# A change to a kernel

A Trainium2 kernel in raw Bass. Each change is traced through the code before it is run; then its result is given, and at the end why.

## The inputs

From the reference program:

~~~python
kernel_name = 'mk_xattn_ffn_d1_seqx_r8_b8fdf1'
~~~

The reference program's inputs, by name, type and shape:

~~~text
x: float32 [64, 64, 128]
ctx_1024: float32 [64, 64, 128]
L0_xattn_Wq: float32 [128, 128]
L0_xattn_bq: float32 [128]
L0_xattn_Wkv: float32 [256, 128]
L0_xattn_bkv: float32 [256]
L0_xattn_q_gamma: float32 [8]
L0_xattn_k_gamma: float32 [8]
L0_ffn_w1: float32 [128, 512]
L0_ffn_b1: float32 [512]
L0_ffn_w2: float32 [512, 128]
L0_ffn_b2: float32 [128]
~~~

## The kernel

This version passes the check below. Parts that the changes do not touch are left out, as marked.

~~~python
from contextlib import ExitStack
import numpy as np
import concourse.bass as bass
from concourse import mybir
F32 = mybir.dt.float32
F16 = mybir.dt.float16
I32 = mybir.dt.int32
ALU = mybir.AluOpType
ACT = mybir.ActivationFunctionType
AX = mybir.AxisListType
P = 128
BATCH, SEQ, DIM = 64, 64, 128
TOKENS = BATCH * SEQ
HEADS, DH = 16, 8
FF = 512
TILES = TOKENS // P
STEPS = TILES // 2
PAIRS = HEADS // 2
ROWS = 32
KT = HEADS * ROWS // P
SIDE = 2 * HEADS * ROWS
K_BASE = SIDE + ROWS
VW = 16
VB = 5
GT = 4
GROUPS = TILES // GT
GTOK = GT * P
CH = FF // P
UNITS = 2
# ... lines 30 to 32 left out
RC = 4 * HEADS + 4
LN_EPS = 1e-5
# ... lines 35 to 38 left out
def xattn_ffn(nc, x_d, ctx_d, wq_d, bq_d, wkv_d, bkv_d, gq_d, gk_d, w1_d, b1_d, w2_d, b2_d, out_d):
    x_tok = x_d.rearrange("b n d -> (b n) d").rearrange("(t p) d -> p t d", p=P)
    c_tok = ctx_d.rearrange("b n d -> (b n) d").rearrange("(t p) d -> p t d", p=P)
# ... lines 42 to 47 stand in the diff
        return not isinstance(n, int) or 0 <= n < count
    ctx = ExitStack()
    with ctx:
        def sb(name, shape, dt=F32):
            return ctx.enter_context(nc.sbuf_tensor(name, shape, dt))
        def ps(name, shape, dt=F32):
            return ctx.enter_context(nc.psum_tensor(name, shape, dt))
        ident = sb("ident", [P, P])
        ident16 = sb("ident16", [P, P], F16)
        pick16 = sb("pick16", [P, P], F16)
        minus_half = sb("minus_half", [P, 4])
        rms_eps = sb("rms_eps", [P, 1])
# ... lines 60 to 64 left out
        wq_c = sb("wq_c", [P, DIM])
        wkv_raw = sb("wkv_raw", [P, 2, DIM])
        wqT = sb("wqT", [P, DIM])
        wqgT = sb("wqgT", [P, DIM])
# ... lines 69 to 74 stand in the diff
        gqk = sb("gqk", [P, DH])
        w1 = sb("w1", [P, FF])
        w1_last = sb("w1_last", [P, FF])
        w2 = sb("w2", [P, CH, DIM])
        B_K, B_2, B_END = 0, DIM, 2 * DIM
        BR = 96
        b_rows = sb("b_rows", [BR, B_END])
        b_rest = sb("b_rest", [BR, B_END])
        b_parts = sb("b_parts", [P, B_END], F16)
        one_row = sb("one_row", [1, P])
        x_all = sb("x_all", [P, TOKENS])
        c_in = [sb(f"c_in{k}", [P, 2, DIM]) for k in range(2)]
        stats = [sb(f"stats{k}", [P, 4, 3]) for k in range(2)]
        stats_guard = sb("stats_guard", [P, 6])
        moments = sb("moments", [P, 1, 2])
        var_eps = sb("var_eps", [P, 4])
        rstd = [sb(f"rstd{k}", [P, 4]) for k in range(2)]
        xn2_all = sb("xn2_all", [P, TOKENS])
        xn = sb("xn", [P, 2, DIM])
        xcT = sb("xcT", [P, 2, 2, P])
        qk_sq = sb("qk_sq", [P, 2, 2, DIM])
        ms = sb("ms", [P, RC])
        ms_ln = sb("ms_ln", [P, RC])
        rms_inv = sb("rms_inv", [P, RC])
        qk_hat = sb("qk_hat", [P, 2, 2, DIM])
        parts = [sb(f"parts{k}", [P, 2 * K_BASE + 32], F16) for k in range(2)]
        def side(buf, which):
            return parts[buf][:, K_BASE * which:K_BASE * which + SIDE]
        def slot(buf, which, n):
            return side(buf, which).rearrange("p (g s d) -> p g s d", s=4, d=DH)[:, :, n, :]
# ... lines 105 to 109 left out
        partsT = [sb(f"partsT{buf}", [P, 2, 2, KT, P], F16) for buf in range(2)]
# ... lines 111 to 114 left out
        den_inv = sb("den_inv", [P, 2 * HEADS])
# ... lines 116 to 118 left out
        minus_max = sb("minus_max", [P, TILES * HEADS], F16)
        row_max = sb("row_max", [P, 4, KT])
# ... lines 121 to 126 stand in the diff
        frac = [sb(f"frac{u}", [P, UW], I32) for u in range(UNITS)]
        g_lo = [sb(f"g_lo{k}", [P, UW]) for k in range(3)]
        y_raw = [sb(f"y_raw{u}", [P, UW]) for u in range(UNITS)]
        act_q = [sb(f"act_q{u}", [P, UW // GTOK, GTOK]) for u in range(UNITS)]
        banks_p = ps("banks_p", [P, 2048])
        bank_in = banks_p[:, 0:512]
        bank_x = banks_p[:, 512:1024]
        bank_qk = banks_p[:, 1024:1536]
        bank_o = banks_p[:, 1536:2048]
        g_hi = banks_p[:, 512:1536]
        qg_k = banks_p[:, 768:1792].rearrange("p (w r) -> p w r", w=2)[:, :, 0:2 * DIM]
        bank_turn = bank_o.bitcast(F16)
# ... lines 139 to 152 stand in the diff
            actq0_used ff_proj ffr_ready y_ready y_stored tail_sum tail_act tail_proj tail_rounded tail_ready""".split()
        S = {n: ctx.enter_context(nc.semaphore(n)) for n in names}
        def wait(eng, name, value):
            if not isinstance(value, int) or value > 0:
                eng.wait_ge(S[name], value)
        def wait_alone(eng, name, value):
            wait(eng, name, value)
            if not isinstance(value, int):
# ... lines 161 to 166 stand in the diff
            with eng.If(bits > SAFE_BITS):
                if before is not None:
# ... lines 169 to 171 left out
                eng.wait_ge(S["g_done"], TILES + 1)
        def tok(step_or_group, tile, tiles_per):
            return bass.ds((step_or_group * tiles_per + tile) * P, P)
        @block.sync
        def _(sp):
            def load_x(s):
                wait(sp, "x_loaded", s * 16)
                sp.dma_start(x_all[:, bass.ds(s * 2 * P, 2 * P)].rearrange("p (t d) -> p t d", t=2),
                             x_tok[:, bass.ds(s * 2, 2), :]).then_inc(S["x_loaded"], 16)
            def load_c(s, par):
                wait(sp, "c_loaded", s * 16)
# ... lines 183 to 191 stand in the diff
            sp.dma_start(b_rows[:, B_2:B_END], b2_d.unsqueeze(0).to_broadcast([BR, DIM])).then_inc(S["b2_loaded"], 16)
            load_x(2)
            load_x(3)
            def guard(t):
                sp.wait_ge(S["g_done"], t + 1)
                sp.dma_start(x_guard[:], x_tok[:, t, :]).then_inc(S["g_loaded"], 16)
                sp.dma_start(c_guard[:], c_tok[:, t, :]).then_inc(S["g_loaded"], 16)
            def turn_parts(s):
                sp.wait_ge(S["hi_ready"], s + 1)
                sp.wait_ge(S["shift_ready"], s + 1)
                sp.wait_ge(S["lo_ready"], s + 1)
                wait(sp, "scores_ready", 4 * (s - 1))
# ... lines 204 to 211 stand in the diff
                if runs(s + 4, STEPS):
                    load_x(s + 4)
                if s == 3:
                    sp.dma_start(w1[:], w1_d).then_inc(S["ffw_loaded"], 16)
                if s == 4:
                    sp.dma_start(w1_last[:], w1_d[DIM - 1:DIM, :].to_broadcast([P, FF])).then_inc(S["ffw_loaded"], 16)
# ... lines 218 to 234 left out
        def _(pool):
# ... lines 236 to 238 left out
            g.affine_select(out=ident[:], in_=ident[:], compare_op=ALU.not_equal, fill=1.0, base=0,
                            pattern=[[-1, P]], channel_multiplier=1).then_inc(S["identity_ready"], 1)
            g.memset(minus_half[:], -0.5).then_inc(S["consts_set"], 1)
            pool.wait_ge(S["consts_set"], 1)
            for k in range(2):
                g.memset(v_blk[k][:], 0.0).then_inc(S["v_cleared"], 1)
            pool.wait_ge(S["v_cleared"], 2)
            pool.wait_ge(S["v_template"], 3)
# ... lines 247 to 254 stand in the diff
                st, rs = stats[i % 2], rstd[i % 2]
                if first:
# ... lines 257 to 285 stand in the diff
                wait(pool, f"parts_t{s % 2}", 32 * (s // 2))
                g.tensor_copy(slot(s % 2, 0, 3)[:, :, 0].rearrange("p (t k i) -> p t k i", t=2, i=4),
                              minus_max[:, s * 2 * HEADS:(s + 1) * 2 * HEADS].rearrange("p (t i k) -> p t k i", t=2, i=4)).then_inc(S["shift_ready"], 1)
            def lows(s):
                wait(pool, "hi_ready", s + 1)
                wait(pool, f"parts_t{s % 2}", 32 * (s // 2))
                g.tensor_tensor(low_slot[s % 2], qk_hat[:].rearrange("p w t (h d) -> p w (t h) d", d=DH), high_slots[s % 2][:, :, :, 0, :],
                                ALU.subtract).then_inc(S["lo_ready"], 1)
            def residual(s):
                wait(pool, "attn_ready", s + 1)
                xs = x_all[:, bass.ds(s * 2 * P, 2 * P)]
                g.tensor_tensor(xs, xs, attn[:], ALU.add).then_inc(S["x1_ready"], 1)
# ... lines 298 to 303 stand in the diff
                if runs(i - 3, STEPS) and i >= STEPS - 2:
                    residual(i - 3)
# ... lines 306 to 325 stand in the diff
                wait(pool, "slope_done", n + 1)
                if gr + 1 < GROUPS:
# ... lines 328 to 330 left out
                g.tensor_tensor(y_raw[u][:], g_lo[n % 3][:], y_raw[u][:], ALU.add).then_inc(S[f"gelu{u}_done"], 1)
            step(STEPS + 1)
            for gr in range(GROUPS - 1):
                f_interpolate(gr, 0)
                if gr == 0:
                    step(STEPS + 2)
                f_interpolate(gr, 1)
            f_interpolate(GROUPS - 1, 0)
        @block.scalar
        def _(act):
# ... lines 341 to 347 stand in the diff
                    act.wait_ge(S["v_template"], 3)
                a.activation(v_blk[k][:].rearrange("p b q h e -> p (b q) (h e)"),
                             v_blank[:].unsqueeze(1).to_broadcast([P, 4 * PAIRS, 2 * VW]), ACT.Copy).then_inc(S["v_blanked"], 1)
            def copy_in(s):
                wait(act, "in_t", s + 1)
                wait(act, "v_proj", s)
                a.activation(xcT[:].rearrange("p a t n -> p (a t n)"), bank_in, ACT.Copy).then_inc(S["in_t_copied"], 1)
            def square(s):
                wait(act, "qk_proj", s + 1)
                wait(act, "ms_ready", s)
                a.activation(qk_sq[:].rearrange("p w t d -> p (w t d)"), bank_qk, ACT.Square).then_inc(S["qk_squared"], 1)
            def rms(s):
                wait(act, "ms_ready", s + 1)
                cols = 4 * HEADS
                if with_rms(s - 2):
                    cols = RC if s >= 5 else RC - 2
                    wait(act, "ln_var", s + 2)
                a.activation(ms_ln[:, 0:cols], ms[:, 0:cols], ACT.Ln, bias=rms_eps[:], scale=1.0 / DH).then_inc(S["ms_logged"], 1)
# ... lines 366 to 372 stand in the diff
                wait(act, "pv_done", s + 1)
                wait(act, "out_back", s)
                a.activation(outT[:].rearrange("p t g n -> p (t g n)"), bank_o, ACT.Copy).then_inc(S["outT_copied"], 1)
# ... lines 376 to 379 left out
            def step(i):
                if runs(i - 1, STEPS):
                    exps(i - 1, 0)
                    exps(i - 1, 1)
                if runs(i + 2, STEPS):
                    copy_in(i + 2)
                if runs(i - 1, STEPS):
                    exps(i - 1, 2)
                if runs(i - 2, STEPS):
                    copy_outT(i - 2)
                if runs(i - 1, STEPS):
                    exps(i - 1, 3)
                if runs(i + 2, STEPS):
# ... lines 393 to 418 stand in the diff
                wait(act, "h_proj", UNITS * (gr - 1))
                a.activation(x2T[gr % 2][:], bank_in, ACT.Copy, scale=FIX).then_inc(S["x2_t_copied"], 1)
# ... lines 421 to 440 left out
            def unit(stage, n):
                if n < UNITS * GROUPS:
                    stage(n // UNITS, n % UNITS)
# ... lines 444 to 480 left out
        def _(dve):
# ... lines 482 to 499 left out
            for buf in range(2):
                v.memset(slot(buf, 1, 3)[:, :, 0], 1.0).then_inc(S["parts_zeroed"], 1)
            dve.wait_ge(S["pick_set"], 1)
            for part in range(3):
                v.memset(pick16[32 * part:32 * part + 1, :], 1.0).then_inc(S["consts_ready"], 1)
            v.memset(minus_max[:], 0.0).then_inc(S["g_done"], 1)
            def by_token(s):
# ... lines 507 to 518 stand in the diff
                v.tensor_reduce(ms[:, 0:4 * HEADS], qk_sq[:].rearrange("p w t (h d) -> p (w t h) d", d=DH), AX.X, ALU.add).then_inc(S["ms_ready"], 1)
            def normalise(s):
                wait(dve, "rms_ready", s + 1)
# ... lines 522 to 527 left out
            def highs(s):
                wait(dve, "qk_normed", s + 1)
                wait(dve, f"parts_t{s % 2}", 32 * (s // 2))
                hat = qk_hat[:].rearrange("p w t (h d) -> p w (t h) d", d=DH)
                v.tensor_copy(high_slots[s % 2], hat.unsqueeze(3).to_broadcast([P, 2, 2 * HEADS, 2, DH])).then_inc(S["hi_ready"], 1)
            def bias_v(s):
# ... lines 534 to 539 left out
                for half in range(2):
                    rows = slice(64 * half, 64 * half + 64)
# ... lines 542 to 545 left out
            def heads_out(s):
# ... lines 547 to 551 left out
                v.tensor_tensor(attn[:].rearrange("p (c d) -> p c d", d=DH), o[:, :, 0:DH],
                                den_inv[:].unsqueeze(2).to_broadcast([P, 2 * HEADS, DH]), ALU.mult).then_inc(S["attn_ready"], 1)
            def step(i):
                if runs(i + 1, STEPS):
                    normalise(i + 1)
                    highs(i + 1)
                if runs(i - 3, STEPS):
# ... lines 559 to 578 stand in the diff
            for gg in range(2):
                v.tensor_copy(wqT[:].rearrange("p (g f i d) -> p g i f d", g=2, f=2, d=DH)[:, gg],
                              bank_x[:, 64 * gg:64 * gg + 64].rearrange("p (i f d) -> p i f d", f=2, d=DH)).then_inc(S["wq_ready"], 1)
            done = 8
            def setup(instruction, then=True):
                nonlocal done
# ... lines 585 to 605 left out
            v.tensor_reduce(bound_sq[:], gqk_sq[:], AX.X, ALU.max).then_inc(S["bound_sq_ready"], 1)
# ... lines 607 to 613 left out
            for half in range(2):
                rows = slice(64 * half, 64 * half + 64)
                for gg in range(2):
                    setup(v.tensor_copy(bv_rep[rows, :, gg, :], kv[rows, 8 * gg + half:8 * gg + 8:2, :, 1]), then=False)
            dve.wait_ge(S["bk_ready"], 2)
            dve.wait_ge(S["setup_dve"], done)
            def guard(t):
                dve.wait_ge(S["g_loaded"], 2 * 16 * t + 32)
# ... lines 622 to 638 stand in the diff
                                    banks_s[j][:].rearrange("p (i k n) -> p i k n", i=2, n=64)[:, :, 0:KT, :],
                                    AX.X, ALU.max).then_inc(S["g_max"], 1)
                dve.wait_ge(S["g_max"], 2 * t + 2)
                v.tensor_scalar(minus_max[:, bass.ds(t * HEADS, HEADS)], row_max[:].rearrange("p i k -> p (i k)"),
                                -1.0, LOWEST_SHIFT, ALU.mult, ALU.max).then_inc(S["g_done"], 1)
# ... lines 644 to 651 left out
            for stage in range(2, 5):
                bias_parts(slice(0, B_END), stage, "b_ready")
            for i in range(1, STEPS - 2):
                step(i)
                if i == 7:
                    dve.wait_ge(S["ffw_loaded"], 16 * 3)
                    v.tensor_tensor(w1[:], w1[:], w1_last[:], ALU.subtract).then_inc(S["ffn_ready"], 1)
# ... lines 659 to 664 stand in the diff
            def f_segment(gr, u):
                n = UNITS * gr + u
# ... lines 667 to 690 left out
            def f_out(gr):
                wait(dve, "ffr_ready", gr + 1)
                xs = x_all[:, gr * GTOK:(gr + 1) * GTOK]
                v.scalar_tensor_tensor(xs, bank_o, ROUND / FIX, xs, ALU.subtract, ALU.add).then_inc(S["y_ready"], 1)
            def group(gr):
                f_rise(gr, 0)
                f_slope(gr, 0)
                if gr >= 1:
# ... lines 699 to 704 stand in the diff
                if gr == 0:
                    heads_out(STEPS - 1)
# ... lines 707 to 713 left out
                    ln2_statistics(STEPS - 1)
            round_first(0)
# ... lines 716 to 730 stand in the diff
            lo = g_lo[(UNITS * GROUPS - 1) % 3]
            dve.wait_ge(S["slope_done"], UNITS * GROUPS)
            dve.wait_ge(S["ff_proj"], last)
            for c in range(2):
                cols = slice(GTOK * c, GTOK * c + GTOK)
                v.tensor_tensor(y_raw[1][:, cols], lo[:, cols], y_raw[1][:, cols], ALU.add).then_inc(S["tail_sum"], 1)
# ... lines 737 to 741 left out
            for half in range(2):
                dve.wait_ge(S["tail_rounded"], half + 1)
                xs = x_all[:, last * GTOK + 2 * DIM * half:last * GTOK + 2 * DIM * half + 2 * DIM]
                v.scalar_tensor_tensor(xs, banks_s[0][:, GTOK * half:GTOK * half + 2 * DIM], ROUND / FIX, xs,
                                       ALU.subtract, ALU.add).then_inc(S["tail_ready"], 1)
        @block.tensor
        def _(pe):
            t_ = nc.tensor
            pe.wait_ge(S["identity_ready"], 1)
# ... lines 751 to 765 stand in the diff
            def transpose_in(s):
                wait(pe, "c_loaded", (s + 1) * 16)
                wait(pe, "in_t_copied", s)
# ... lines 769 to 799 stand in the diff
                    for half in range(2):
                        w = wvT[:, half, :, :, :].rearrange("p i g d -> p (i g d)")
                        last = t_.matmul(bank_x[64 * half:64 * half + 64, 64 * b:64 * b + 64],
                                         xcT[:, 1, b // 2, 64 * (b % 2):64 * (b % 2) + 64], w, start=True, stop=True)
                last.then_inc(S["v_proj"], 1)
            def scores(s, t):
                wait(pe, f"parts_t{s % 2}", 32 * (s // 2 + 1))
                for i in range(4):
                    if t == 0:
                        wait(pe, "probs_ready", 4 * s + i - 3)
                    rg = slice(ROWS * i, ROWS * i + ROWS)
                    for k in range(KT):
                        half, gg = k % 2, k // 2
                        for b in range(2):
                            cols, c0 = slice(64 * b, 64 * b + 64), (2 * t + gg) * P + 64 * b
                            last = t_.matmul(bank_s(i)[64 * half:64 * half + 64, c0:c0 + 64],
# ... lines 816 to 819 left out
            def times_v(s, t):
# ... lines 821 to 824 left out
                for gg in range(2):
                    for b in range(2):
                        for i in range(4):
                            c0 = (2 * t + gg) * P + 64 * b
                            last = t_.matmul(bank_o[ROWS * i:ROWS * i + ROWS, c0:c0 + 64],
# ... lines 830 to 834 left out
            def out_back(s):
                wait(pe, "outT_copied", s + 1)
                for a in range(4):
                    last = t_.transpose(bank_o[:, P * a:P * a + P], outT[:, a // 2, a % 2, :], ident[:])
                last.then_inc(S["out_back"], 1)
            def step(i):
                for t in range(2):
                    if runs(i - 1, STEPS):
                        scores(i - 1, t)
                if runs(i + 2, STEPS):
                    transpose_in(i + 2)
                for t in range(2):
                    if runs(i - 2, STEPS):
                        times_v(i - 2, t)
                if runs(i + 2, STEPS):
# ... lines 850 to 876 stand in the diff
                    rg = slice(ROWS * i, ROWS * i + ROWS)
# ... lines 878 to 888 stand in the diff
                if gr == 0:
                    pe.wait_ge(S["in_t_copied"], STEPS)
                wait(pe, "x2_t_copied", gr)
                for t in range(GT):
                    last = t_.transpose(bank_in[:, P * t:P * t + P], xn2_all[:, (GT * gr + t) * P:(GT * gr + t + 1) * P], ident[:])
                last.then_inc(S["x2_t"], 1)
            def hidden(gr, u):
# ... lines 896 to 898 left out
                for c in range(CH // UNITS):
                    f0 = P * (CH // UNITS * u + c)
                    last = t_.matmul(banks_s[u][:, GTOK * c:GTOK * (c + 1)], w1[:, f0:f0 + P], x2T[gr % 2][:], start=True, stop=True)
                last.then_inc(S["h_proj"], 1)
            def down(gr, u):
# ... lines 904 to 910 left out
                for t in range(GT):
                    out = bank_o[:, DIM * t:DIM * t + DIM]
                    for c in range(CH // UNITS):
                        last = t_.matmul(out, act_q[u][:, c, P * t:P * t + P], w2[:, CH // UNITS * u + c, :],
# ... lines 915 to 1002 left out
~~~

## The check

Each version is built for the chip and then run in the instruction-level simulator with its race detector on. The run must end, and the outputs must be finite and agree with the reference within bounds. A version can fail by a data race, a semaphore race, a deadlock, NaN or inf, wrong values, a read of memory that it has not written, or a refusal by the build. The simulator fills memory that was never written with NaN and refuses most reads of bytes that still belong to an earlier tile. The race detector takes semaphore waits and drains, with what follows from them, as order. Queue order serves between TensorE's matmuls and transposes, except in the row-tile case below; on another engine it does not order a compute instruction's write after an earlier compute instruction's read, whatever the distance. It also counts as data races, when nothing orders them, two engines on one PSUM bank and 32-partition quadrant, reads included; two matmuls from different row tiles of one tiling mode into one bank and quadrant; and two Pool instructions in which different Q7 cores both read or both write the same 16 partitions, the cores being counted from each operand's start partition. A wait on an engine's compute instruction covers its earlier compute instructions. Most reads of SBUF or PSUM bytes last written under another tensor's name are refused, padding included.

## Change 1, to the kernel above

~~~diff
--- before.py
+++ after.py
@@ -42,6 +42,8 @@
     out_tok = out_d.rearrange("b n d -> (b n) d").rearrange("(t p) d -> p t d", p=P)
     wkv_v = wkv_d.rearrange("(c p) i -> p c i", p=P)
     w2_v = w2_d.rearrange("(c p) d -> p c d", p=P)
+    def powers(i):
+        return i + 4 if i < 1 else i + 4 - (STEPS - 3)
     def with_rms(i):
         return 1 <= i <= STEPS - 3
     def runs(n, count):
@@ -69,6 +71,8 @@
         wkT = sb("wkT", [P, HEADS, DH])
         wvT = sb("wvT", [P, 2, 4, 2, DH])
         bkv_rep = sb("bkv_rep", [P, 2 * DIM])
+        bkv_row = sb("bkv_row", [1, 2 * DIM])
+        bk_row = sb("bk_row", [1, DIM])
         bv_rep = sb("bv_rep", [P, 4, 2, DH])
         gq_rep = sb("gq_rep", [P, DH])
         gk_rep = sb("gk_rep", [P, DH])
@@ -121,6 +125,16 @@
         x_guard = sb("x_guard", [P, DIM])
         c_guard = sb("c_guard", [P, DIM])
         xn_guard = sb("xn_guard", [P, 1, DIM])
+        g_var_eps = sb("g_var_eps", [P, 1])
+        g_rstd = sb("g_rstd", [P, 1])
+        g_xcT = sb("g_xcT", [P, 2, P])
+        g_sq = sb("g_sq", [P, 2, DIM])
+        g_ms = sb("g_ms", [P, 2 * HEADS])
+        g_ms_ln = sb("g_ms_ln", [P, 2 * HEADS])
+        g_rms_inv = sb("g_rms_inv", [P, 2 * HEADS])
+        g_hat = sb("g_hat", [P, 2, DIM])
+        g_parts = sb("g_parts", [P, 2, SIDE // 2], F16)
+        g_partsT = sb("g_partsT", [P, 2, KT, P], F16)
         x2T = [sb(f"x2T{k}", [P, GTOK]) for k in range(2)]
         hz = [sb(f"hz{u}", [P, UW]) for u in range(UNITS)]
         seg0 = [sb(f"seg0{u}", [P, UW]) for u in range(UNITS)]
@@ -139,14 +153,17 @@
         banks_s = [ps(f"banks_s{t}", [P, 1024]) for t in range(2)]
         def bank_s(i):
             return banks_s[i // 2][:, 512 * (i % 2):512 * (i % 2 + 1)]
-        names = """wq_loaded wkv_loaded bq_loaded gammas_loaded bkv_loaded b2_loaded ffw_loaded b1_loaded identity_set identity_ready consts_set consts_ready
-            pick_set one_set b_zeroed v_template v_cleared v_ones v_blanked parts_zeroed parts_cleared wq_centred wq_transposed wkv_transposed wq_ready wqg_ready w_ready setup_dve
-            gqk_ready bk_ready b_ready ffn_ready
-            x_loaded c_loaded c_free ln_stats ln_var ln_rstd xn_ready
+        g_in = bank_s(0)[:, 256:512]
+        g_q = bank_s(1)[:, 256:384]
+        g_qk = bank_s(2)[:, 256:512]
+        names = """wq_loaded wkv_loaded bq_loaded gammas_loaded bkv_row_loaded bkv_loaded b2_loaded ffw_loaded b1_loaded identity_set identity_ready consts_set consts_ready
+            pick_set one_set b_zeroed v_template v_cleared v_ones v_blanked parts_zeroed g_cleared wq_centred wq_transposed wkv_transposed wq_ready wqg_ready w_ready w_ready_act setup_dve
+            gqk_ready bk_row_ready bk_ready b_ready ffn_ready
+            x_loaded c_loaded c_free ln_stats ln_var ln_rstd xn_centred xn_first xn_ready
             in_t in_t_copied qk_proj qk_squared ms_ready ms_logged rms_ready qk_normed
             hi_ready shift_ready lo_ready parts_t0 parts_t1 scores_ready probs_ready v_proj v_evac
             pv_done outT_copied out_back den_ready attn_ready x1_ready
-            bound_sq_ready g_done g_loaded g_stats g_moments g_var g_rstd g_xn g_in_t g_in_copied
+            bound_sq_ready g_done g_loaded g_stats g_moments g_var g_rstd g_centred g_xn g_in_t g_in_copied
             g_qk g_squared g_ms g_logged g_rms g_normed  g_high g_parts_t g_parts_copied g_scores g_max
             ln2_stats xn2_ready x2_t x2_t_copied hz_first h_proj hz_ready
             seg_ready frac_ready glo_ready ghi_ready rise_ready slope_done gelu0_done gelu1_done actq0_ready actq1_ready
@@ -161,6 +178,8 @@
                 eng.nop(nofuse=True)
         block = ctx.enter_context(nc.Block())
         SAFE_BITS = int(np.float32((SAFE_SCORE / DH) ** 2).view(np.int32))
+        def kvT(gg):
+            return (bank_qk, bank_o)[gg][:, 0:DIM].rearrange("p (h d e) -> p h d e", d=DH, e=2)
         def guarded(eng, tile_stages, before=None):
             eng.wait_ge(S["bound_sq_ready"], 1)
             bits = eng.value_load(bound_sq[0:1, 0:1].bitcast(I32))
@@ -183,9 +202,9 @@
                 wait(sp, "c_free", s * 16 if not isinstance(s, int) or s > 1 else 0)
                 sp.dma_start(c_in[par][:], c_tok[:, bass.ds(s * 2, 2), :]).then_inc(S["c_loaded"], 16)
             load_x(0)
+            sp.dma_start(wq_c[:, DIM - 1:DIM], bq_d.unsqueeze(1)).then_inc(S["bq_loaded"], 16)
             load_c(0, 0)
-            for dst, src in ((gq_rep[:], gq_d), (gk_rep[:], gk_d)):
-                sp.dma_start(dst, src.unsqueeze(0).to_broadcast([P, DH])).then_inc(S["gammas_loaded"], 16)
+            sp.dma_start(bkv_row[:], bkv_d.unsqueeze(0)).then_inc(S["bkv_row_loaded"], 16)
             sp.dma_start(bkv_rep[:], bkv_d.unsqueeze(0).to_broadcast([P, 2 * DIM])).then_inc(S["bkv_loaded"], 16)
             load_x(1)
             load_c(1, 1)
@@ -204,8 +223,8 @@
                 for which in range(2):
                     sp.dma_start_transpose(partsT[s % 2][:, which, :, :, :].rearrange("p t k n -> p (t k) n"),
                                            side(s % 2, which)).then_inc(S[f"parts_t{s % 2}"], 16)
+            load_c(2, 0)
             guarded(sp, guard)
-            load_c(2, 0)
             for s in range(STEPS):
                 if runs(s + 3, STEPS):
                     load_c(s + 3, (s + 1) % 2)
@@ -247,8 +266,16 @@
             for k in range(2):
                 g.tensor_copy(v_blk[k][:].rearrange("p b q h e -> p (b q) h e")[:, :, :, DH],
                               v_blank[:].rearrange("p (h e) -> p h e", e=VW)[:, :, DH].unsqueeze(1).to_broadcast([P, 4 * PAIRS, 2])).then_inc(S["v_ones"], 1)
-            def unit(out, x, mean, by, done):
-                g.tensor_scalar(out[:, 0:DIM - 1], x[:, 0:DIM - 1], mean, by, ALU.subtract, ALU.mult).then_inc(S[done], 1)
+            def centre(out, x, mean, n, done):
+                return g.tensor_tensor(out[:, :, 0:DIM - 1], x.rearrange("p (t d) -> p t d", t=n)[:, :, 0:DIM - 1],
+                                       mean.to_broadcast([P, n, DIM - 1]), ALU.subtract).then_inc(S[done], 1)
+            def scale(out, by, n, done):
+                return g.tensor_tensor(out[:, :, 0:DIM - 1], out[:, :, 0:DIM - 1],
+                                       by.unsqueeze(2).to_broadcast([P, n, DIM - 1]), ALU.mult).then_inc(S[done], 1)
+            def centre_x(s):
+                wait(pool, "ln_stats", s + 1)
+                wait(pool, "in_t", s)
+                centre(xn[:], x_all[:, s * 2 * P:(s + 1) * 2 * P], stats[(s - 3) % 2][:, 0:2, 1:2], 2, "xn_centred")
             def norms(i):
                 first, second = runs(i + 3, STEPS), runs(i - 3, STEPS)
                 cols = slice(0 if first else 2, 4 if second else 2)
@@ -257,29 +284,23 @@
                     wait(pool, "ln_stats", i + 4)
                 if second:
                     wait(pool, "ln2_stats", i - 2)
-                wait(pool, "xn_ready", 2 * min(i + 2, STEPS))
+                wait(pool, "xn_ready", min(i + 2, STEPS - 1))
                 wait(pool, "xn2_ready", 2 * (i - 4))
                 if with_rms(i):
                     rs = rms_inv[:, 4 * HEADS:RC]
                     wait(pool, "ms_logged", i + 2)
                     g.tensor_scalar(ms[:, 4 * HEADS + cols.start:4 * HEADS + cols.stop], st[:, cols, 2], DH / DIM, DH * (LN_EPS - RMS_EPS),
                                     ALU.mult, ALU.add).then_inc(S["ln_var"], 1)
-                    if first:
-                        wait(pool, "in_t", i + 3)
                     pool.wait_ge(S["rms_ready"], i + 3)
                 else:
                     g.tensor_scalar(var_eps[:, cols], st[:, cols, 2], 1.0 / DIM, LN_EPS, ALU.mult, ALU.add).then_inc(S["ln_var"], 1)
                     pool.wait_ge(S["ln_var"], i + 4)
                     g.tensor_tensor(rs[:, cols], var_eps[:, cols], minus_half[:, cols], ALU.pow).then_inc(S["ln_rstd"], 1)
-                    if first:
-                        wait(pool, "in_t", i + 3)
-                    pool.wait_ge(S["ln_rstd"], i + 4 if i < 1 else i + 4 - (STEPS - 3))
-                for t in range(2):
-                    if first:
-                        unit(xn[:, t, :], x_all[:, tok(i + 3, t, 2)], st[:, t, 1:2], rs[:, t:t + 1], "xn_ready")
-                for t in range(2):
-                    if second:
-                        unit(xn2_all[:, tok(i - 3, t, 2)], x_all[:, tok(i - 3, t, 2)], st[:, 2 + t, 1:2], rs[:, 2 + t:3 + t], "xn2_ready")
+                    if first and i > -3:
+                        pool.wait_ge(S["ln_rstd"], powers(i))
+                if first and i > -3:
+                    pool.wait_ge(S["xn_centred"], i + 3)
+                    scale(xn[:], rs[:, 0:2], 2, "xn_ready")
             def shift(s):
                 if s == 0:
                     pool.wait_ge(S["parts_zeroed"], 6)
@@ -298,6 +319,8 @@
             def step(i):
                 if runs(i - 3, STEPS) and i < STEPS - 2:
                     residual(i - 3)
+                if runs(i + 3, STEPS) and i > -3:
+                    centre_x(i + 3)
                 if runs(i + 1, STEPS):
                     shift(i + 1)
                     lows(i + 1)
@@ -306,20 +329,20 @@
                 norms(i)
             step(-3)
             g.tensor_copy(ident16[:], ident[:]).then_inc(S["consts_ready"], 1)
+            step(-2)
             def clear_parts():
-                pool.wait_ge(S["parts_zeroed"], 6)
-                g.memset(parts[0][:], 0.0).then_inc(S["parts_cleared"], 1)
-                pool.wait_ge(S["parts_cleared"], 1)
-                g.memset(slot(0, 1, 3)[:, :, 0], 1.0).then_inc(S["parts_cleared"], 1)
+                g.memset(g_parts[:], 0.0).then_inc(S["g_cleared"], 1)
             def guard(t):
                 wait_alone(pool, "g_moments", t + 1)
-                g.tensor_scalar(var_eps[:, 0:1], moments[:, :, 1], 1.0, LN_EPS, ALU.mult, ALU.add).then_inc(S["g_var"], 1)
+                g.tensor_scalar(g_var_eps[:], moments[:, :, 1], 1.0, LN_EPS, ALU.mult, ALU.add).then_inc(S["g_var"], 1)
+                centre(xn_guard[:], x_guard[:], moments[:, :, 0:1], 1, "g_centred")
                 pool.wait_ge(S["g_var"], t + 1)
-                g.tensor_tensor(rstd[0][:, 0:1], var_eps[:, 0:1], minus_half[:, 0:1], ALU.pow).then_inc(S["g_rstd"], 1)
-                wait_alone(pool, "g_rstd", t + 1)
-                unit(xn_guard[:, 0, :], x_guard[:], moments[:, 0, 0:1], rstd[0][:, 0:1], "g_xn")
+                g.tensor_tensor(g_rstd[:], g_var_eps[:], minus_half[:, 0:1], ALU.pow).then_inc(S["g_rstd"], 1)
+                pool.wait_ge(S["g_centred"], t + 1)
+                pool.wait_ge(S["g_rstd"], t + 1)
+                scale(xn_guard[:], g_rstd[:], 1, "g_xn")
             guarded(pool, guard, clear_parts)
-            for i in range(-2, STEPS + 1):
+            for i in range(-1, STEPS + 1):
                 step(i)
             def f_interpolate(gr, u):
                 n = UNITS * gr + u
@@ -341,7 +364,8 @@
             a = nc.scalar
             act.dma_start(wkv_raw[:], wkv_v).then_inc(S["wkv_loaded"], 16)
             act.dma_start(wq_raw[:], wq_d).then_inc(S["wq_loaded"], 16)
-            act.dma_start(wq_c[:, DIM - 1:DIM], bq_d.unsqueeze(1)).then_inc(S["bq_loaded"], 16)
+            for dst, src in ((gq_rep[:], gq_d), (gk_rep[:], gk_d)):
+                act.dma_start(dst, src.unsqueeze(0).to_broadcast([P, DH])).then_inc(S["gammas_loaded"], 16)
             a.preload_act_table_set("natural_log_exp_and_others")
             def blank_v(k):
                 if k == 2:
@@ -366,7 +390,7 @@
                 wait(act, "ms_logged", s + 1)
                 wait(act, "qk_normed", s)
                 if with_rms(s - 2):
-                    wait(act, "xn_ready", 2 * min(s + 1, STEPS))
+                    wait(act, "xn_ready", min(s, STEPS - 1))
                     wait(act, "xn2_ready", 2 * (s - 5))
                 a.activation(rms_inv[:, 0:cols], ms_ln[:, 0:cols], ACT.Exp, scale=-0.5).then_inc(S["rms_ready"], 1)
             def copy_outT(s):
@@ -393,26 +417,34 @@
                     square(i + 2)
                 if runs(i + 2, STEPS):
                     rms(i + 2)
-            act.wait_ge(S["setup_dve"], 5)
-            for k in range(2, 4):
-                blank_v(k)
+            blank_v(2)
+            act.wait_ge(S["wkv_transposed"], 1)
+            for half in range(2):
+                a.activation(wkT[:, 8 + 4 * half:12 + 4 * half, :], kvT(1)[:, half::2, :, 0], ACT.Copy).then_inc(S["w_ready_act"], 1)
+                a.activation(wvT[:, half, :, 1, :], kvT(1)[:, half::2, :, 1], ACT.Copy).then_inc(S["w_ready_act"], 1)
             def guard(t):
                 act.wait_ge(S["g_in_t"], t + 1)
-                a.activation(xcT[:, :, 0, :], bank_in[:, 0:2 * P].rearrange("p (a n) -> p a n", a=2), ACT.Copy).then_inc(S["g_in_copied"], 1)
+                a.activation(g_xcT[:].rearrange("p a n -> p (a n)"), g_in, ACT.Copy).then_inc(S["g_in_copied"], 1)
                 act.wait_ge(S["g_qk"], t + 1)
-                a.activation(qk_sq[:, 0, :, :], bank_qk.rearrange("p (w r) -> p w r", w=2)[:, :, 0:DIM], ACT.Square).then_inc(S["g_squared"], 1)
+                a.activation(g_sq[:, 0, :], g_q, ACT.Square).then_inc(S["g_squared"], 1)
+                a.activation(g_sq[:, 1, :], g_qk[:, DIM:2 * DIM], ACT.Square).then_inc(S["g_squared"], 1)
                 act.wait_ge(S["g_ms"], t + 1)
-                a.activation(ms_ln[:, 0:2 * HEADS], ms[:, 0:2 * HEADS], ACT.Ln, bias=rms_eps[:], scale=1.0 / DH).then_inc(S["g_logged"], 1)
+                a.activation(g_ms_ln[:], g_ms[:], ACT.Ln, bias=rms_eps[:], scale=1.0 / DH).then_inc(S["g_logged"], 1)
                 act.wait_ge(S["g_logged"], t + 1)
-                a.activation(rms_inv[:, 0:2 * HEADS], ms_ln[:, 0:2 * HEADS], ACT.Exp, scale=-0.5).then_inc(S["g_rms"], 1)
+                a.activation(g_rms_inv[:], g_ms_ln[:], ACT.Exp, scale=-0.5).then_inc(S["g_rms"], 1)
                 act.wait_ge(S["g_parts_t"], t + 1)
-                a.activation(partsT[0][:, :, 0, :, :].rearrange("p w k n -> p w (k n)"), bank_turn.rearrange("p (w r) -> p w r", w=2), ACT.Copy).then_inc(S["g_parts_copied"], 1)
+                a.activation(g_partsT[:].rearrange("p w k n -> p w (k n)"), bank_turn.rearrange("p (w r) -> p w r", w=2), ACT.Copy).then_inc(S["g_parts_copied"], 1)
+            act.wait_ge(S["setup_dve"], 5)
+            copy_in(0)
             guarded(act, guard)
-            copy_in(0)
-            blank_v(4)
             square(0)
             rms(0)
-            for i in range(-1, STEPS - 2):
+            blank_v(3)
+            copy_in(1)
+            blank_v(4)
+            square(1)
+            rms(1)
+            for i in range(0, STEPS - 2):
                 step(i)
             def copy_x2(gr):
                 wait(act, "x2_t", gr + 1)
@@ -507,12 +539,23 @@
                 return x_all[:, bass.ds(s * 2 * P, 2 * P)].rearrange("p (t d) -> p d t", t=2)
             def ln_statistics(s):
                 wait(dve, "x_loaded", (s + 1) * 16)
-                wait(dve, "xn_ready", 2 * (s - 1))
+                wait(dve, "xn_ready", s - 2)
                 v.bn_stats(stats[(s - 3) % 2][:, 0:2, :].rearrange("p t e -> p (t e)"), by_token(s)).then_inc(S["ln_stats"], 1)
             def ln2_statistics(s):
                 wait(dve, "x1_ready", s + 1)
                 wait(dve, "xn2_ready", 2 * (s - 1))
                 v.bn_stats(stats[(s + 3) % 2][:, 2:4, :].rearrange("p t e -> p (t e)"), by_token(s)).then_inc(S["ln2_stats"], 1)
+            def norm_x2(s):
+                if with_rms(s + 3):
+                    wait(dve, "rms_ready", s + 6)
+                    rs = rms_inv[:, 4 * HEADS:RC]
+                else:
+                    wait(dve, "ln_rstd", powers(s + 3))
+                    rs = rstd[(s + 3) % 2]
+                st = stats[(s + 3) % 2]
+                for t in range(2):
+                    v.tensor_scalar(xn2_all[:, tok(s, t, 2)][:, 0:DIM - 1], x_all[:, tok(s, t, 2)][:, 0:DIM - 1], st[:, 2 + t, 1:2], rs[:, 2 + t:3 + t],
+                                    ALU.subtract, ALU.mult).then_inc(S["xn2_ready"], 1)
             def mean_square(s):
                 wait(dve, "qk_squared", s + 1)
                 wait(dve, "ms_logged", s)
@@ -559,20 +602,29 @@
                     ln2_statistics(i - 3)
                 if runs(i + 4, STEPS):
                     ln_statistics(i + 4)
+                if runs(i - 4, STEPS):
+                    norm_x2(i - 4)
                 if runs(i + 2, STEPS):
                     mean_square(i + 2)
                     bias_v(i + 2)
                 if runs(i - 2, STEPS) and i < STEPS - 3:
                     heads_out(i - 2)
+            ln_statistics(0)
             dve.wait_ge(S["wq_loaded"], 16)
             v.tensor_scalar(wq_c[:, 0:DIM - 1], wq_raw[:, 0:DIM - 1], wq_raw[:, DIM - 1:DIM], None, ALU.subtract).then_inc(S["wq_centred"], 1)
-            ln_statistics(0)
+            dve.wait_ge(S["bkv_row_loaded"], 16)
+            row = bkv_row[:].rearrange("p (h d e) -> p h d e", d=DH, e=2)
+            for gg in range(2):
+                v.tensor_copy(bk_row[:, 64 * gg:64 * gg + 64].rearrange("p (f i d) -> p f i d", f=2, d=DH),
+                              row[:, 8 * gg:8 * gg + 8, :, 0].rearrange("p (i f) d -> p f i d", f=2)).then_inc(S["bk_row_ready"], 1)
             dve.wait_ge(S["wkv_transposed"], 1)
-            for gg in range(2):
-                kvT = bank_qk[:, DIM + DIM * gg:2 * DIM + DIM * gg].rearrange("p (h d e) -> p h d e", d=DH, e=2)
-                for half in range(2):
-                    v.tensor_copy(wkT[:, 8 * gg + 4 * half:8 * gg + 4 * half + 4, :], kvT[:, half::2, :, 0]).then_inc(S["w_ready"], 1)
-                    v.tensor_copy(wvT[:, half, :, gg, :], kvT[:, half::2, :, 1]).then_inc(S["w_ready"], 1)
+            for half in range(2):
+                v.tensor_copy(wkT[:, 4 * half:4 * half + 4, :], kvT(0)[:, half::2, :, 0]).then_inc(S["w_ready"], 1)
+                v.tensor_copy(wvT[:, half, :, 0, :], kvT(0)[:, half::2, :, 1]).then_inc(S["w_ready"], 1)
+            dve.wait_ge(S["ln_rstd"], 1)
+            for t in range(2):
+                v.tensor_scalar(xn[:, t, 0:DIM - 1], x_all[:, P * t:P * t + DIM - 1], stats[1][:, t, 1:2], rstd[1][:, t:t + 1],
+                                ALU.subtract, ALU.mult).then_inc(S["xn_first"], 1)
             dve.wait_ge(S["gammas_loaded"], 32)
             v.scalar_tensor_tensor(gqk[:], gq_rep[:], float(DH) ** -0.5, gk_rep[:], ALU.mult, ALU.mult).then_inc(S["gqk_ready"], 1)
             dve.wait_ge(S["wq_transposed"], 1)
@@ -622,17 +674,16 @@
                 v.bn_stats(stats_guard[:], x_guard[:]).then_inc(S["g_stats"], 1)
                 wait_alone(dve, "g_stats", t + 1)
                 v.bn_aggr(moments[:, 0, :], stats_guard[:]).then_inc(S["g_moments"], 1)
-                dve.wait_ge(S["g_squared"], t + 1)
-                v.tensor_reduce(ms[:, 0:2 * HEADS], qk_sq[:, 0, :, :].rearrange("p q (h d) -> p (q h) d", d=DH), AX.X, ALU.add).then_inc(S["g_ms"], 1)
+                dve.wait_ge(S["g_squared"], 2 * t + 2)
+                v.tensor_reduce(g_ms[:], g_sq[:].rearrange("p q (h d) -> p (q h) d", d=DH), AX.X, ALU.add).then_inc(S["g_ms"], 1)
                 dve.wait_ge(S["g_rms"], t + 1)
-                hat = qk_hat[:, 0, :, :].rearrange("p t (h d) -> p (t h) d", d=DH)
-                v.tensor_tensor(qk_hat[:, 0, :, :].rearrange("p t (h d) -> p t h d", d=DH),
-                                qg_k[:, :, 0:DIM].rearrange("p w (e d) -> p w e d", d=DH),
-                                rms_inv[:, 0:2 * HEADS].rearrange("p (w e) -> p w e", w=2).unsqueeze(3).to_broadcast([P, 2, HEADS, DH]), ALU.mult).then_inc(S["g_normed"], 1)
+                v.tensor_tensor(g_hat[:].rearrange("p t (h d) -> p (t h) d", d=DH), g_qk.rearrange("p (e d) -> p e d", d=DH),
+                                g_rms_inv[:].unsqueeze(2).to_broadcast([P, 2 * HEADS, DH]), ALU.mult).then_inc(S["g_normed"], 1)
                 dve.wait_ge(S["g_normed"], t + 1)
-                dve.wait_ge(S["parts_cleared"], 2)
+                dve.wait_ge(S["g_cleared"], 1)
                 for which in range(2):
-                    v.tensor_copy(slot(0, which, 1)[:, 0:HEADS, :], hat[:, HEADS * which:HEADS * which + HEADS, :]).then_inc(S["g_high"], 1)
+                    v.tensor_copy(g_parts[:, which, :].rearrange("p (g s d) -> p g s d", s=4, d=DH)[:, :, 1, :],
+                                  g_hat[:, which, :].rearrange("p (h d) -> p h d", d=DH)).then_inc(S["g_high"], 1)
                 dve.wait_ge(S["g_scores"], t + 1)
                 for j in range(2):
                     v.tensor_reduce(row_max[:, 2 * j:2 * j + 2, :],
@@ -659,6 +710,7 @@
             normalise(STEPS - 1)
             highs(STEPS - 1)
             heads_out(STEPS - 5)
+            norm_x2(STEPS - 6)
             def round_first(u):
                 dve.wait_ge(S["h_proj"], u + 1)
                 v.tensor_scalar(hz[u][:], g_hi, ROUND, None, ALU.add).then_inc(S["hz_first"], 1)
@@ -699,6 +751,8 @@
                     f_round(gr - 1, 1)
                 if gr + 1 < GROUPS:
                     f_segment(gr + 1, 0)
+                    if 1 <= gr <= 2:
+                        norm_x2(STEPS - 3 + gr)
                     f_fraction(gr + 1, 0)
                 f_rise(gr, 1)
                 f_slope(gr, 1)
@@ -716,15 +770,18 @@
             ln2_statistics(STEPS - 5)
             f_segment(0, 0)
             f_fraction(0, 0)
+            norm_x2(STEPS - 5)
             heads_out(STEPS - 4)
             ln2_statistics(STEPS - 4)
             round_first(1)
             f_segment(0, 1)
             f_fraction(0, 1)
+            norm_x2(STEPS - 4)
             heads_out(STEPS - 3)
             ln2_statistics(STEPS - 3)
             heads_out(STEPS - 2)
             ln2_statistics(STEPS - 2)
+            norm_x2(STEPS - 3)
             for gr in range(GROUPS):
                 group(gr)
             last = GROUPS - 1
@@ -751,15 +808,14 @@
             def warm(times):
                 for _ in range(times):
                     t_.matmul(banks_s[1][:, 0:512], ident[:], ident[:].unsqueeze(1).to_broadcast([P, 4, P]), start=True, stop=True)
-            warm(1)
+            warm(2)
             pe.wait_ge(S["wkv_loaded"], 16)
             for c in range(2):
-                last = t_.transpose(bank_qk[:, DIM * (c + 1):DIM * (c + 2)], wkv_raw[:, c, :], ident[:])
+                last = t_.transpose((bank_qk, bank_o)[c][:, 0:DIM], wkv_raw[:, c, :], ident[:])
             last.then_inc(S["wkv_transposed"], 1)
             pe.wait_ge(S["wq_centred"], 1)
             pe.wait_ge(S["bq_loaded"], 16)
             t_.transpose(bank_x[:, 0:DIM], wq_c[:], ident[:]).then_inc(S["wq_transposed"], 1)
-            warm(1)
             def bias(bank, b0, width, times):
                 t_.matmul(bank.rearrange("p (t d) -> p t d", t=times), pick16[:],
                           b_parts[:, b0:b0 + width].unsqueeze(1).to_broadcast([P, times, width]), start=True, stop=False)
@@ -769,31 +825,41 @@
                 for t in range(2):
                     last = t_.transpose(bank_in[:, P * (2 + t):P * (3 + t)], c_in[s % 2][:, t, :], ident[:])
                 last.then_inc(S["c_free"], 32 if s == 0 else 16)
-                wait(pe, "xn_ready", 2 * (s + 1))
+                if s == 0:
+                    pe.wait_ge(S["xn_first"], 2)
+                else:
+                    wait(pe, "xn_ready", s)
                 for t in range(2):
                     last = t_.transpose(bank_in[:, P * t:P * t + P], xn[:, t, :], ident[:])
                 last.then_inc(S["in_t"], 1)
+            def early_bias():
+                pe.wait_ge(S["one_set"], 1)
+                pe.wait_ge(S["bk_row_ready"], 2)
+                t_.matmul(bank_qk[:, 2 * DIM:4 * DIM].rearrange("p (t d) -> p t d", t=2), one_row[:],
+                          bk_row[:].unsqueeze(1).to_broadcast([1, 2, DIM]), start=True, stop=False)
             def project(s):
                 wait(pe, "qk_normed", s)
                 wait(pe, "v_evac", 2 * s)
+                if s == 0:
+                    pe.wait_ge(S["w_ready"], 4)
+                    pe.wait_ge(S["w_ready_act"], 4)
+                if s == 3:
+                    pe.wait_ge(S["b_ready"], 1)
+                if s < 3:
+                    early_bias()
+                else:
+                    bias(bank_qk[:, 2 * DIM:4 * DIM], B_K, DIM, 2)
                 wait(pe, "in_t_copied", s + 1)
                 for t in range(2):
-                    t_.matmul(bank_qk[:, DIM * t:DIM * (t + 1)], xcT[:, 0, t, :], wqT[:], start=True, stop=True)
-                early = s < 3
-                if s == 3:
-                    pe.wait_ge(S["b_ready"], 1)
-                if not early:
-                    bias(bank_qk[:, 2 * DIM:4 * DIM], B_K, DIM, 2)
+                    t_.matmul(bank_qk[:, DIM * (2 + t):DIM * (3 + t)], xcT[:, 1, t, :], wkT[:].rearrange("p h d -> p (h d)"),
+                              start=False, stop=(t == 1))
+                if s == 0:
+                    pe.wait_ge(S["wq_ready"], 2)
                 for t in range(2):
-                    last = t_.matmul(bank_qk[:, DIM * (2 + t):DIM * (3 + t)], xcT[:, 1, t, :], wkT[:].rearrange("p h d -> p (h d)"),
-                                     start=(early and t == 0), stop=(not early and t == 1))
-                if early:
-                    if s == 0:
-                        pe.wait_ge(S["one_set"], 1)
-                        pe.wait_ge(S["bk_ready"], 2)
-                    last = t_.matmul(bank_qk[:, 2 * DIM:4 * DIM].rearrange("p (t d) -> p t d", t=2), one_row[:],
-                                     b_rows[0:1, B_K:B_K + DIM].unsqueeze(1).to_broadcast([1, 2, DIM]), start=False, stop=True)
+                    last = t_.matmul(bank_qk[:, DIM * t:DIM * (t + 1)], xcT[:, 0, t, :], wqT[:], start=True, stop=True)
                 last.then_inc(S["qk_proj"], 1)
+                if s == 0:
+                    pe.wait_ge(S["wqg_ready"], 1)
                 for t in range(2):
                     t_.matmul(bank_x[:, DIM * (2 + t):DIM * (3 + t)], xcT[:, 0, t, :], wqgT[:], start=True, stop=True)
                 for b in range(4):
@@ -850,27 +916,20 @@
                     project(i + 2)
                 if runs(i - 2, STEPS):
                     out_back(i - 2)
-            pe.wait_ge(S["wq_ready"], 2)
-            pe.wait_ge(S["wqg_ready"], 1)
-            pe.wait_ge(S["w_ready"], 8)
-            pe.wait_ge(S["consts_ready"], 4)
             def guard(t):
                 pe.wait_ge(S["g_xn"], t + 1)
-                t_.transpose(bank_in[:, 0:P], xn_guard[:, 0, :], ident[:])
-                t_.transpose(bank_in[:, P:2 * P], c_guard[:], ident[:]).then_inc(S["g_in_t"], 1)
-                pe.wait_ge(S["one_set"], 1)
-                pe.wait_ge(S["bk_ready"], 2)
+                t_.transpose(g_in[:, 0:P], xn_guard[:, 0, :], ident[:])
+                t_.transpose(g_in[:, P:2 * P], c_guard[:], ident[:]).then_inc(S["g_in_t"], 1)
                 pe.wait_ge(S["g_in_copied"], t + 1)
-                t_.matmul(bank_qk[:, 0:DIM], xcT[:, 0, 0, :], wqT[:], start=True, stop=True)
-                t_.matmul(bank_qk[:, 2 * DIM:3 * DIM], xcT[:, 1, 0, :], wkT[:].rearrange("p h d -> p (h d)"), start=True, stop=False)
-                t_.matmul(bank_qk[:, 2 * DIM:3 * DIM], one_row[:], b_rows[0:1, B_K:B_K + DIM], start=False, stop=True)
-                t_.matmul(bank_x[:, 2 * DIM:3 * DIM], xcT[:, 0, 0, :], wqgT[:], start=True, stop=True).then_inc(S["g_qk"], 1)
+                t_.matmul(g_q, g_xcT[:, 0, :], wqT[:], start=True, stop=True)
+                t_.matmul(g_qk[:, 0:DIM], g_xcT[:, 0, :], wqgT[:], start=True, stop=True)
+                t_.matmul(g_qk[:, DIM:2 * DIM], one_row[:], bk_row[:], start=True, stop=False)
+                t_.matmul(g_qk[:, DIM:2 * DIM], g_xcT[:, 1, :], wkT[:].rearrange("p h d -> p (h d)"), start=False, stop=True).then_inc(S["g_qk"], 1)
                 pe.wait_ge(S["g_high"], 2 * t + 2)
                 for which in range(2):
-                    rows = side(0, which)
                     for k in range(KT):
                         c0 = (which * KT + k) * P
-                        last = t_.transpose(bank_turn[:, c0:c0 + P], rows[:, P * k:P * k + P], ident16[:])
+                        last = t_.transpose(bank_turn[:, c0:c0 + P], g_parts[:, which, P * k:P * k + P], ident16[:])
                 last.then_inc(S["g_parts_t"], 1)
                 pe.wait_ge(S["g_parts_copied"], t + 1)
                 for i in range(4):
@@ -878,11 +937,16 @@
                     for k in range(KT):
                         for b in range(2):
                             cols = slice(64 * b, 64 * b + 64)
-                            last = t_.matmul(bank_s(i)[cols, 64 * k:64 * k + 64], partsT[0][rg, 0, 0, k, cols], partsT[0][rg, 1, 0, k, cols],
+                            last = t_.matmul(bank_s(i)[cols, 64 * k:64 * k + 64], g_partsT[rg, 0, k, cols], g_partsT[rg, 1, k, cols],
                                              start=True, stop=True, tile_position=(ROWS * i, 64 * b))
                 last.then_inc(S["g_scores"], 1)
+            transpose_in(0)
+            project(0)
+            transpose_in(1)
+            pe.wait_ge(S["consts_ready"], 4)
             guarded(pe, guard)
-            for i in range(-2, STEPS - 2):
+            project(1)
+            for i in range(0, STEPS - 2):
                 step(i)
             def transpose_x2(gr):
                 wait(pe, "xn2_ready", 4 * (gr + 1))
~~~

### Trace

1. Hunks in order.
- `powers(i)` added: `ln_rstd` count after `norms(i)`.
- New SBUF: `bkv_row`, `bk_row`, and private guard buffers `g_var_eps` to `g_partsT`.
- New PSUM views `g_in`, `g_q`, `g_qk` in columns 256 up of score banks 0, 1, 2; semaphores renamed or added.
- `kvT(gg)`: column 0:128 of `bank_qk` or `bank_o`.
- SP: bq load moved in, `bkv_row` load added, gammas moved to ACT, `load_c(2, 0)` ahead of the guard.
- Pool: `unit` split into `centre`/`scale`; xn2 work leaves Pool; `xn_ready` becomes one per step from s=1; step(-2) precedes the guard.
- ACT: half of the wkv copies, `copy_in(0)` before the guard, steps unrolled.
- DVE: xn(0) through `xn_first`, `norm_x2`, `bk_row`, private guard buffers.
- PE: wkv transposes into two banks, bias first in `project`, two transposes and `project(0)` before the guard.

2. Setup banks. PE writes `bank_qk[:, 0:128]` and `bank_o[:, 0:128]`; DVE reads the first, ACT the second. Can PE meet either reader? The wq transpose goes to `bank_x`. `project(0)` writes `bank_qk` after `w_ready` 4, and DVE gives 2x2 = 4. ACT gives 2x2 = 4 on `w_ready_act`, awaited too, so later `bank_o` writes are covered. `bank_x` is written after `wq_ready` 2 and `wqg_ready` 1. No shared bank.

3. Layout. wkT index 8gg+4half+j takes head 8gg+half+2j. `bk_row` has order (f i d) from (i f), head 2i+f in the group: the same order. The source is the `bkv_row` load, awaited by DVE at 16, and PE waits for `bk_row_ready` 2.

4. Accumulation in `project`. The bias over columns 256:512 has start=True and sets the bits; both K matmuls have start=False and add. The Q matmuls with start=True clear the bank's bits, not its data (the Trainium skill's PSUM page), and nothing accumulates into K afterwards. For s=3 on, `bias(...)` opens the group likewise, after `b_ready`. Values hold.

5. xn chain. `norms(-3)` writes `rstd[1][:, 0:2]` from `stats[1]`; DVE waits `ln_rstd` 1 and writes xn, `xn_first` 2. PE transposes and gives `in_t` 1. `centre_x(1)` waits `in_t` 1 before overwriting xn, then `scale` waits `xn_centred` 1 = i+3 at i=-2. `xn_ready` 1 feeds `transpose_in(1)`, which waits s=1. Middle, i=5: `centre_x(8)` needs `in_t` 8, `scale` needs `xn_centred` 8, and the result is `xn_ready` 8. Last, i=12: `xn_ready` 15, which `min(i + 2, STEPS - 1)` never exceeds.

6. Does `norms(-2)` overwrite `var_eps` while the pow of i=-3 still reads it, its own wait having gone? Before it stands `centre_x(1)`, waiting `in_t` 1, which follows `xn_first`, which follows DVE's `ln_rstd` 1. Ordered across engines.

7. The same question at the tail, where `ln_rstd` is no longer awaited on Pool.
- i=15 waits `ln2_stats` 13, that is `ln2_statistics(12)`, which DVE issues after `norm_x2(11)` waited `ln_rstd` powers(14)=5.
- i=16 waits `ln2_stats` 14, after `norm_x2(12)` waited 6.
- i=17 waits 15, and `norm_x2(13)` comes after `ln2_statistics(14)`, so that route fails. But `residual(14)` runs on Pool after the pow of i=16, and `ln2_statistics(14)` waits `x1_ready` 15; the increment covers earlier Pool instructions.
- i=18: `residual(15)` does the same with `ln2_stats` 16.

All four are ordered.

8. Stats reuse. `ln_statistics(s)` rewrites `stats[(s-3)%2]`, last used for s-2, and waits `xn_ready` s-2, the new count of exactly that step. s=2 has no positive wait, and the earlier reader is DVE's own `xn_first`; queue order is not enough. The printed `dve.wait_ge(S["setup_dve"], done)` waits on later DVE instructions and covers it. `ln2_statistics(s)` waits `xn2_ready` 2(s-1), covering `norm_x2(s-2)`.

9. `norm_x2` sequence: the loop at i=4..13 gives s=0..9, then 10, 11, 12, 13, then groups 1 and 2 give 14 and 15. `ln2_statistics(14)` needs s=12 done, and `ln2_statistics(15)` in group 0 needs 13; both precede. For s=10, `with_rms(13)` holds and `rms_ready` 16 is the total. For s=15, powers(18)=9: four early powers plus i=14..18. `transpose_x2(7)` needs 32 = 2x16.

10. `rms_inv` reuse. `rms(s)` waits `xn_ready` s and `xn2_ready` 2(s-5); `rms(s-1)` served xn index s and x2 index s-6. Both match. Cycle? DVE step s-2 does `norm_x2(s-6)`, which waits `rms_ready` s (the previous one), before `mean_square(s)`. No cycle. `rstd[0]` at i=16 waits `xn2_ready` 24, so `norm_x2(11)` is done.

11. Deadlock from `centre_x` ahead of `lows`. Pool step i waits `in_t` i+3, PE's `transpose_in(i+2)`, behind `scores(i-1)`. Those need `lo_ready` i, Pool step i-2. At i=1, `scores(0)` needs `lows(0)` from Pool step -1. Clear.

12. Guard entry. PE goes through `transpose_in(0)`, `project(0)`, `transpose_in(1)`. The last needs `xn_ready` 1, from Pool step(-2), hence `ln_stats` 2. The place of `ln_statistics(1)` is left out. If it stood after DVE's guard, a taken guard would hang; an untaken one would not. This cannot be settled from printed lines. `load_c(2, 0)` waits `c_free` 32, which `transpose_in(0)` gives before the guard. ACT reaches `copy_in(0)` after `setup_dve` 5.

13. Guard buffers. Scores use columns 0:256 of each score bank, the inputs 256 up. Live `bank_x`, `bank_qk`, xcT and `parts` are untouched. `g_parts` is 16x4x8 = 512 wide, cleared on Pool, with DVE waiting `g_cleared` 1. Slot 1 alone is nonzero, so the product is high times high. `g_sq` gets two increments per tile, and DVE waits 2t+2. ACT reads follow `g_qk` on the last matmul; the next tile waits through `g_done` and the loads. `bank_turn` is free then.

14. Constant column 127 of xn: its writer is left out. PE now waits on DVE, which waited on Pool's `ln_rstd`, so a setup write on either engine is covered. The added SBUF is about 9 KiB; the total cannot be formed.

15. Start of the loops. ACT now does square(0), rms(0), copy_in(1), square(1), rms(1), and PE project(1), the former steps -2 and -1. `copy_in(1)` waits `v_proj` 1, given before the guard. `project(1)` needs `qk_normed` 1 and `v_evac` 2, from DVE.

16. Weighing: no printed line gives a fault. The riskiest new access is Pool's `var_eps` rewrite without its own wait, closed at i=17 by `residual(14)` and `x1_ready` 15. The remaining doubt is the unseen `ln_statistics(1)`, with a deadlock when the guard is taken. The forecast is that the version will pass.

Verdict before the run: it passes the check (chance of passing: 77 in 100).

### Result

The version passed the check.

## Why change 1 passed

A near version failed with a data race:

~~~text
PsumBankConflict: PSUM bank conflict (core 0): PE WRITE(banks_p) and the earlier Activation READ(banks_p) both use PSUM bank 2, partitions 0-31, and nothing orders them: the earlier instruction is Activation instruction #137 and engine PE is only synchronized with Activation instructions through #135.
Prior Instruction I-1109 : ACT Activation wait:S[ms_ready]>=15 out=[dt.float32@qk_sq_set:[[512, 128], [1, 512]]] in=[dt.float32@banks_p_set+1024:[[2048, 128], [1, 512]], 0, 1, 0] func=ActivationFunctionType.Square  update:S[qk_squared]++1
[cut]
~~~

From that version to this one:

~~~diff
--- before.py
+++ after.py
@@ -446,6 +446,4 @@
             rms(1)
             for i in range(0, STEPS - 2):
-                step(i)
-            for i in range(-1, STEPS - 2):
                 step(i)
             def copy_x2(gr):
@@ -951,6 +949,4 @@
             for i in range(0, STEPS - 2):
                 step(i)
-            for i in range(-2, STEPS - 2):
-                step(i)
             def transpose_x2(gr):
                 wait(pe, "xn2_ready", 4 * (gr + 1))
~~~

The easiest place to break was the rearranged start of the pipeline. `project(0)`, `transpose_in(1)`, `copy_in(0)`, `square(0)` and their neighbours now stand before the loops, so each index must still be issued exactly once. The loops `for i in range(0, STEPS - 2)` run i = 0 to 13. PE projects 0 and 1 outside and 2 to 15 inside, and ACT squares the same set.

Reuse of `bank_qk` rests on `wait(pe, "qk_normed", s)` in `project(s)`. DVE's normalise of s-1 waits `rms_ready` s, and ACT issues that after `square(s-1)`.

The near version keeps the old loops behind the new ones. The named reader waits `ms_ready` >= 15, which is `square(15)` on columns 1024:1536, bank 2. PE then enters `step(-2)`. There `project(0)` waits for `qk_normed` 0, which `wait` skips, and its other thresholds were met long ago. Likely the unordered writer is its `early_bias` matmul into `bank_qk`; the message does not name the PE instruction.

The deciding rule, from the message and the Trainium skill's page on PSUM, is that two engines on one bank and quadrant must be ordered. The page reports an error and wrong data for such overlaps on trn2; this version was not run on a chip.

The trace in hindsight. The forecast was right. Steps 5 to 10 decided it: the counts recompute, with powers(14) = 5, powers(15) = 6, powers(18) = 9 and `ln2_statistics(14)` ordered by `x1_ready` 15. Step 15 listed the start of the loops and `qk_normed` 1, but did not count that each of the 16 indices is issued once, which is what the near version breaks.

Step 8 assumed where `ln_statistics(2)` stands, and step 14 the writer of column 127; both are left out. The pass settles these for the simulated run. Step 12's doubt over `ln_statistics(1)` is settled only for the guard path that the check took, and the result does not show which.

To carry over. When pipeline steps are peeled off before a loop, list the indices each engine issues across the peeled calls and all remaining loops. Where the semaphores only count up, as here, waits computed from an index that is issued a second time are already met and protect nothing.
